# Recalibrated cost model and lead limits of the static attention schedule, a deeper ring of transposed probabilities, and PV gating by output part

A Trainium2 kernel in raw Bass, reviewed for correctness before it was run.

## The reference

~~~python
import numpy as np
import jax
import jax.numpy as jnp
def _softmax(x, axis=-1):
    return jax.nn.softmax(x, axis=axis)
def _gelu(x):
    return jax.nn.gelu(x, approximate=True)
def _silu(x):
    return jax.nn.silu(x)
def _sigmoid(x):
    return jax.nn.sigmoid(x)
def _layernorm(x, axis=-1, eps=1e-05):
    m = jnp.mean(x, axis=axis, keepdims=True)
    v = jnp.var(x, axis=axis, keepdims=True)
    return (x - m) / jnp.sqrt(v + eps)
def _scatter_add(tgt, idx, src, axis=0):
    return tgt.at[idx].add(src)
def _segment_sum(src, seg, n):
    return jax.ops.segment_sum(src, seg, n)
kernel_name = 'mk_adaln_d1_jaxref_r8_ba7110'
def setup_inputs(seed: int=0):
    np.random.seed(seed)
    _w = jnp.asarray
    def _L0_attn_setup():
        import jax, jax.numpy as jnp
        import numpy as np
        B, S, E = (2, 256, 128)
        H, D = (16, 64)
        def _attention(q, k, v):
            dtype = q.dtype
            logits = jnp.einsum('bqhd,bkhd->bhqk', q.astype(jnp.float32), k.astype(jnp.float32))
            logits = logits / jnp.sqrt(jnp.float32(q.shape[-1]))
            mask = jnp.tril(jnp.ones((q.shape[1], q.shape[1]), dtype=jnp.bool_))
            neg = jnp.asarray(-0.7 * jnp.finfo(logits.dtype).max, dtype=logits.dtype)
            logits = jnp.where(mask, logits, neg)
            probs = jax.nn.softmax(logits, axis=-1).astype(dtype)
            return jnp.einsum('bhqk,bkhd->bqhd', probs, v)
        key = jax.random.key(seed)
        k1, k2, k3 = jax.random.split(key, 3)
        x = jax.random.normal(k1, (B, S, E), dtype=jnp.float32)
        w_qkv = jax.random.normal(k2, (E, H, 3 * D), dtype=jnp.float32) * 0.01
        w_out = jax.random.normal(k3, (H, D, E), dtype=jnp.float32) * 0.01
        return {'x': x, 'w_qkv': w_qkv, 'w_out': w_out}
    _L0_attn_in = _L0_attn_setup()
    def _L0_ffn_setup():
        import jax, jax.numpy as jnp
        import numpy as np
        D_MODEL, D_FF, N_EXP = (128, 512, 8)
        key = jax.random.key(seed)
        ks = jax.random.split(key, 8)
        s = lambda fan_in: 1.0 / np.sqrt(fan_in)
        x = jax.random.normal(ks[0], (4, 256, D_MODEL), dtype=jnp.float32)
        Wr = jax.random.uniform(ks[1], (N_EXP, D_MODEL), jnp.float32, -s(D_MODEL), s(D_MODEL))
        br = jax.random.uniform(ks[2], (N_EXP,), jnp.float32, -s(D_MODEL), s(D_MODEL))
        W1 = jax.random.uniform(ks[3], (N_EXP, D_FF, D_MODEL), jnp.float32, -s(D_MODEL), s(D_MODEL))
        b1 = jax.random.uniform(ks[4], (N_EXP, D_FF), jnp.float32, -s(D_MODEL), s(D_MODEL))
        W2 = jax.random.uniform(ks[5], (N_EXP, D_MODEL, D_FF), jnp.float32, -s(D_FF), s(D_FF))
        b2 = jax.random.uniform(ks[6], (N_EXP, D_MODEL), jnp.float32, -s(D_FF), s(D_FF))
        return {'x': x, 'Wr': Wr, 'br': br, 'W1': W1, 'b1': b1, 'W2': W2, 'b2': b2}
    _L0_ffn_in = _L0_ffn_setup()
    _L0_c = _w((lambda *s: np.random.randn(*s).astype(np.float32) * 0.05)(1, 128))
    _L0_wmod = _w((lambda *s: np.random.randn(*s).astype(np.float32) * 0.05)(128, 6 * 128) * 128 ** (-0.5))
    _d = {'L0_attn_x': _L0_attn_in['x'], 'L0_attn_w_qkv': _L0_attn_in['w_qkv'], 'L0_attn_w_out': _L0_attn_in['w_out'], 'L0_ffn_Wr': _L0_ffn_in['Wr'], 'L0_ffn_br': _L0_ffn_in['br'], 'L0_ffn_W1': _L0_ffn_in['W1'], 'L0_ffn_b1': _L0_ffn_in['b1'], 'L0_ffn_W2': _L0_ffn_in['W2'], 'L0_ffn_b2': _L0_ffn_in['b2'], 'L0_c': _L0_c, 'L0_wmod': _L0_wmod}
    _x0 = _d['L0_attn_x']
    _d['L0_attn_x'] = jax.random.normal(jax.random.fold_in(jax.random.key(seed), 1), (1, 2048, 128), dtype=_x0.dtype)
    del _x0
    return _d
def reference(L0_attn_x, L0_attn_w_qkv, L0_attn_w_out, L0_ffn_Wr, L0_ffn_br, L0_ffn_W1, L0_ffn_b1, L0_ffn_W2, L0_ffn_b2, L0_c, L0_wmod):
    def _L0_attn_ref(x, w_qkv, w_out):
        import jax, jax.numpy as jnp
        import numpy as np
        B, S, E = (2, 256, 128)
        H, D = (16, 64)
        def _attention(q, k, v):
            dtype = q.dtype
            logits = jnp.einsum('bqhd,bkhd->bhqk', q.astype(jnp.float32), k.astype(jnp.float32))
            logits = logits / jnp.sqrt(jnp.float32(q.shape[-1]))
            mask = jnp.tril(jnp.ones((q.shape[1], q.shape[1]), dtype=jnp.bool_))
            neg = jnp.asarray(-0.7 * jnp.finfo(logits.dtype).max, dtype=logits.dtype)
            logits = jnp.where(mask, logits, neg)
            probs = jax.nn.softmax(logits, axis=-1).astype(dtype)
            return jnp.einsum('bhqk,bkhd->bqhd', probs, v)
        qkv = jnp.einsum('bse,ehd->bshd', x, w_qkv)
        q, k, v = jnp.split(qkv, 3, axis=-1)
        out = _attention(q, k, v)
        return jnp.einsum('bshd,hde->bse', out, w_out)
    def _L0_ffn_ref(x, Wr, br, W1, b1, W2, b2):
        import jax, jax.numpy as jnp
        import numpy as np
        D_MODEL, D_FF, N_EXP = (128, 512, 8)
        B, S, D = x.shape
        xf = x.reshape(-1, D)
        logits = xf @ Wr.T + br
        expert_idx = jnp.argmax(logits, axis=-1)
        h = jax.nn.relu(jnp.einsum('td,efd->etf', xf, W1) + b1[:, None, :])
        y = jnp.einsum('etf,edf->etd', h, W2) + b2[:, None, :]
        out = y[expert_idx, jnp.arange(xf.shape[0])]
        return out.reshape(B, S, D)
    x = L0_attn_x
    mod = (_silu(L0_c) @ L0_wmod).reshape(L0_c.shape[0], 6, 1, -1)
    sa, ca, ga, sb, cb, gb = (mod[:, 0], mod[:, 1], mod[:, 2], mod[:, 3], mod[:, 4], mod[:, 5])
    ga = (2 * (ga >= 0) - 1) * jnp.maximum(jnp.abs(ga), 0.25)
    gb = (2 * (gb >= 0) - 1) * jnp.maximum(jnp.abs(gb), 0.25)
    h = _layernorm(x, axis=-1) * (1 + ca) + sa
    x = x + ga * _L0_attn_ref(h, L0_attn_w_qkv, L0_attn_w_out)
    h = _layernorm(x, axis=-1) * (1 + cb) + sb
    x = x + gb * _L0_ffn_ref(h, L0_ffn_Wr, L0_ffn_br, L0_ffn_W1, L0_ffn_b1, L0_ffn_W2, L0_ffn_b2)
    return x
_drawn_inputs = setup_inputs
def setup_inputs(seed=0):
    import zlib
    import numpy as np
    out = dict(_drawn_inputs(seed))
    spreads = {}
    factors = {'L0_attn_w_qkv': 8.0,
     'L0_attn_w_out': 8.0,
     'L0_ffn_br': 3.139,
     'L0_ffn_b1': 8.0,
     'L0_ffn_b2': 8.0}
    for name, (base, spread) in spreads.items():
        noise = np.random.default_rng([zlib.crc32(name.encode()), seed]).standard_normal(out[name].shape)
        drawn = base * np.exp(spread * noise) if base else spread * noise
        out[name] = jnp.asarray(drawn.astype(out[name].dtype))
    for name, factor in factors.items():
        out[name] = (out[name] * factor).astype(out[name].dtype)
    return out
~~~

## The kernel before

This version passed the check below.

Parts that the change does not touch are left out, as marked.

~~~python
from collections import deque, namedtuple
from contextlib import ExitStack
import concourse.bass as bass
from concourse import mybir
ALU = mybir.AluOpType
ACT = mybir.ActivationFunctionType
AX = mybir.AxisListType
F32 = mybir.dt.float32
F32R = mybir.dt.float32r
I32 = mybir.dt.int32
P = 128
BANK = 512
RING = 4
TURN_BANKS = 3
QG = 256
PAIRS = 8
GROUPS = 8
CHUNKS = 4
PT_SLOTS = 12
PV_BATCH = 11
SCORE_LEAD = 1.4
SCORE_TILES = 20.0
TAKE_ACT = -400.0
TAKE_DVE = 0.0
ADD_DVE = 0.0
PROJ_LEAD = 1
NE = 8
SMALLS_AT = 60000.0
W_LAND = 9500.0
BLANK_ROWS = 7
LN_EPS = 1e-5
MASKED = -2.38e38
LOWEST = -3.4e38
MOD_MIN = 0.25
HOP = 60.0
DRAIN = 180.0
DOUBLING = 2400.0
PUT = 3600.0
GET = 4800.0
PUTS = 4
SQUARE = 32
NEVER = 1e18
Step = namedtuple("Step", "kind key bank use")
def tiles_of(g):
    return 2 * g + 2
def chunks(g):
    return (tiles_of(g) + 3) // 4
def piece(g, r, c):
    tiles = 2 * g + r // 2 + 1
    starts = list(range(0, tiles, BANK // P)) + [tiles]
    if tiles > 1 and tiles % (BANK // P) == 1:
        starts[-2] -= 1
    return starts[c] * P, (starts[c + 1] - starts[c]) * P
def parts_of(p):
    return [(0, 4), (4, 4), (8, 4), (12, 4)] if p < PAIRS - 1 else [(0, 4), (4, 4), (8, 4), (12, 2), (14, 2)]
def groups_of(p, i):
    first, n = parts_of(p)[i]
    return range(first // 2, (first + n) // 2)
def group_before(p, g, n=1):
    i = p * GROUPS + g - n
    return (i // GROUPS, i % GROUPS) if i >= 0 else None
class Plan:
    IN_RING = ("score", "out", "proj", "back", "small", "turn2", "route", "rank", "total", "wturn")
    EMPTIES = {"top": "score", "lo": "proj", "value": "proj", "add": "out", "resid": "back", "smalls": "small",
               "mod2": "turn2", "pick": "route", "slots": "rank", "ends": "total", "wtake": "wturn"}
    def __init__(self):
        groups = [(p, g) for p in range(PAIRS) for g in range(GROUPS)]
        scores = [(p, g, r, c) for p, g in groups for r in range(4) for c in range(chunks(g))]
        turns = [(p, g, j) for p, g in groups for j in range(tiles_of(g))]
        parts = [(p, c) for p in range(PAIRS) for c in range(CHUNKS)]
        splits = [(p, c, j) for p, c in parts for j in range(2)]
        norms = [(p, i) for p in range(PAIRS) for i in range(len(parts_of(p)))]
        ends = [(PAIRS - 1, i) for i in range(len(parts_of(PAIRS - 1)))]
        keys = dict(score=scores, turn=turns, pv=turns, out=norms,
                    proj=[(p, c, j) for p, c in parts for j in range(3)], back=ends,
                    top=scores, exp=[(p, g, r) for p, g in groups for r in range(4)], take=turns,
                    hi=splits, lo=splits, value=parts, sum=groups, norm=norms,
                    add=norms, resid=ends,
                    small=[(0, 0)], smalls=[(0, 0)], fresh=ends, turn2=ends, mod2=ends, route=ends, pick=ends,
# ... lines 80 to 82 left out
        self.number = {key: i for i, key in enumerate(turns)}
        self.total = {kind: len(of) for kind, of in keys.items()}
        self.ahead = {kind: deque(of) for kind, of in keys.items()}
        self.done = {}
        self.uses = {}
        self.emptied = {}
        self.taken = {}
        self.mode = ""
        self.pe, self.act, self.dve = [], [], []
        clock = {"pe": 0.0, "act": 0.0, "dve": 0.0}
        while any(self.ahead.values()):
            engine = min(clock, key=lambda e: clock[e])
            now = clock[engine]
            soon = {kind: self.ready(kind, self.ahead[kind][0]) for kind in self.KINDS[engine] if self.ahead[kind]}
            kind = self.choose_pe(now, soon) if engine == "pe" else self.choose(engine, now, soon)
            if kind is None:
                later = [t for t in soon.values() if now < t < NEVER] + [max(t, now + 5.0) for e, t in clock.items() if e != engine]
                clock[engine] = min(later)
                assert now < 1e8
                continue
            key = self.ahead[kind].popleft()
            clock[engine] = end = now + self.took(kind, key, engine)
            self.finish(kind, key, engine, end)
        self.span = max(clock.values())
        self.sp = self.transfers()
        self.last_score = self.bank_of("score", *scores[-1])
        self.ring_uses = [len(range(b, len(self.uses), RING)) for b in range(RING)]
    BY_PART = ("norm", "add", "resid", "fresh", "mod2", "pick")
    CLOSING = ("out", "back", "turn2", "route", "rank", "total")
    KINDS = dict(pe=("score", "turn", "pv", "out", "proj", "back", "small", "turn2", "route", "rank", "total", "wturn"),
                 act=("hi", "value", "take", "exp", "mod2", "wtake"),
                 dve=("norm", "sum", "lo", "add", "resid", "top", "take", "smalls", "fresh", "pick", "slots", "ends"))
    FIRST = dict(act=("hi", "value"), dve=("sum", "norm", "lo"))
    BIAS = dict(act=dict(take=TAKE_ACT), dve=dict(take=TAKE_DVE, add=ADD_DVE))
    def at(self, kind, *key):
        return self.done.get((kind, key), NEVER)
    def ring_free(self):
        u = len(self.uses)
        return self.emptied.get(u - RING, NEVER) if u >= RING else 0.0
    def ready(self, kind, key):
        at, p, g = self.at, key[0], key[1]
        if kind == "score":
            return max([self.ring_free(), at("lo", p, g // 2, 0)] +
                       [at("lo", p, c, 1) + DOUBLING for c in range(g // 2 + 1)])
        if kind == "turn":
            n = self.number[key]
            free = self.taken.get(n - TURN_BANKS, NEVER) if n >= TURN_BANKS else 0.0
            return max([free] + [at("exp", p, g, r) for r in range(0 if key[2] <= 2 * g else 2, 4)])
        if kind == "pv":
            past = group_before(p, g) if key[2] == 0 and g % 2 == 0 else None
            return max(at("take", *key), at("value", p, key[2] // 4), at("norm", past[0], past[1] // 2) if past else 0.0)
        if kind == "out":
            return max(at("norm", p, g), self.ring_free())
        if kind == "back":
            return max(at("add", p, g), self.ring_free())
        if kind == "proj":
            last = (("score", p - 1, 2 * g + 1, 3, chunks(2 * g + 1) - 1), ("score", p - 1, GROUPS - 1, 3, g),
                    ("pv", p - 1, GROUPS - 1, 4 * g + 3))[key[2]]
            return max(self.ring_free(), at(*last) if p else 0.0)
        if kind == "top":
            past = group_before(p, g, 2)
            k0, w = piece(g, key[2], key[3])
            behind = 0.0
            if past and k0 < tiles_of(past[1]) * P:
                behind = at("turn", past[0], past[1], min((k0 + w) // P, tiles_of(past[1])) - 1)
            return max(at("score", *key), behind)
        if kind == "exp":
            return at("top", p, g, key[2], chunks(g) - 1)
        if kind == "take":
            n = self.number[key]
            return max(at("turn", *key), at("pv", *self.turns[n - PT_SLOTS]) if n >= PT_SLOTS else 0.0)
        if kind == "sum":
            return max(at("exp", p, g, r) for r in range(4))
        if kind == "norm":
            last = groups_of(p, g)[-1]
            i = p * CHUNKS + min(g, CHUNKS - 1) - 2
            return max([self.got(p, last), at("pv", p, last, tiles_of(last) - 1)] +
                       ([at("out", i // CHUNKS, i % CHUNKS)] if i >= 0 else []))
        if kind == "value":
            return at("proj", p, g, 2)
        if kind == "small":
            return max(SMALLS_AT, self.ring_free())
        if kind == "fresh":
            return at("resid", p, g)
        if kind == "total":
            return max(at("pick", p, len(parts_of(p)) - 1), self.ring_free())
        if kind == "wturn":
            free = max(at("pv", p, GROUPS - 1, tiles_of(GROUPS - 1) - 1),
                       at("turn", p, GROUPS - 2, tiles_of(GROUPS - 2) - 1) + W_LAND,
                       at("score", p, GROUPS - 1, 3, chunks(GROUPS - 1) - 1) + W_LAND)
            return max(free, self.ring_free())
        if kind in self.IN_RING:
            return max(at({"turn2": "fresh", "route": "mod2", "rank": "pick"}[kind], *key), self.ring_free())
        return at({"hi": "proj", "lo": "hi", "add": "out", "resid": "back", "smalls": "small", "mod2": "turn2",
                   "pick": "route", "slots": "rank", "ends": "total", "wtake": "wturn"}[kind], *key)
    def get_from(self, p, g):
        before = p * CHUNKS + g // 2 - 2
        free = self.at("norm", before // CHUNKS, before % CHUNKS) if before >= 0 else 0.0
        return max(self.at("sum", p, g) + PUT, free)
    def got(self, p, g):
        return self.get_from(p, g) + GET
    def transfers(self):
        steps = []
        for p in range(PAIRS):
            for g in range(GROUPS):
                steps.append((self.at("sum", p, g), "put", (p, g)))
                steps.append((self.get_from(p, g), "get", (p, g)))
            if p + 1 < PAIRS:
                steps.append((self.at("lo", p, 1, 1) + HOP, "qkv_weights", (p + 1,)))
                steps.append((max(self.at("lo", p, 2, 1), self.at("out", p - 1, CHUNKS - 1) if p else 0.0) + HOP,
                              "out_weights", (p + 1,)))
        rows = (NE - 1) * PAIRS * GROUPS // 4 * P + (PAIRS * 2 + NE - 1) * P
        self.blanks = [(i, min(i + BLANK_ROWS, rows // P)) for i in range(0, rows // P, BLANK_ROWS)]
        quiet = [(p, g) for p in range(PAIRS - 1) for g in range(GROUPS - 4, GROUPS - 1)]
        for (p, g), rows in zip(quiet, self.blanks):
            steps.append((self.get_from(p, g) + HOP, "blank", rows))
        assert len(quiet) >= len(self.blanks)
        order = [Step(kind, key, 0, 0) for _, kind, key in sorted(steps)]
        begun = [0, 0]
        for s in order:
            if s.kind in ("put", "get"):
                begun[s.kind == "get"] += 1
                assert begun[0] - begun[1] <= PUTS
        return order
    def bank_of(self, kind, *key):
        u = self.uses[kind, key]
        return u % RING, u // RING
    def took(self, kind, key, engine):
        whole = kind in ("turn", "pv", "take") and key[2] <= 2 * key[1]
        if engine == "pe":
            columns = self.mode == "pv"
            if kind == "pv":
                return (432.0 if whole else 218.0) + (0.0 if columns else 142.0)
            switch = 97.0 if columns else 0.0
            if kind == "score":
                return 2 * (max(piece(*key[1:])[1], 2 * P) / 2.4 + 18.0) + switch + (0.0 if self.mode == "score" else 50.0)
            if kind == "turn":
                return (436.0 if whole else 218.0) + switch + (56.0 if columns else 0.0)
            if kind == "wturn":
                return (870.0 if key[1] >= NE else 436.0) + switch
            if kind == "proj":
                return 866.0 + switch
            n = 1.0 if kind in ("small", "total") else parts_of(key[0])[key[1]][1] / 4.0
            return n * {"out": 862.0, "back": 436.0, "small": 200.0, "turn2": 436.0, "route": 440.0,
                        "rank": 700.0, "total": 400.0}[kind] + switch
        if kind == "top":
            return piece(*key[1:])[1] / 0.96 + 245.0 + (165.0 if key[3] == chunks(key[1]) - 1 else 0.0)
        if kind == "exp":
            return 0.84 * (2 * key[1] + key[2] // 2 + 1) * P + 477.0
        if kind == "take":
            return 150.0 + (BANK if whole else QG) / (1.2 if engine == "act" else 0.96)
        n = parts_of(key[0])[key[1]][1] / 4.0 if kind in self.BY_PART else 1.0
        return {"hi": 1190.0, "lo": 1384.0, "value": 580.0, "sum": 360.0, "norm": 160.0 + 530.0 * n,
                "add": 160.0 + 590.0 * n, "resid": 500.0 + 1700.0 * n, "smalls": 200.0, "fresh": 2400.0 + 1030.0 * n,
                "mod2": 240.0 + 530.0 * n, "pick": 800.0 + 1000.0 * n, "slots": 1200.0, "ends": 3300.0,
                "wtake": 590.0}[kind]
    def finish(self, kind, key, engine, end):
        bank = use = 0
        if kind in self.IN_RING:
            u = self.uses[kind, key] = len(self.uses)
            bank, use = u % RING, u // RING
        self.done[kind, key] = end + HOP + (DRAIN if engine == "pe" else 0.0)
        if engine == "pe":
            self.mode = kind
        if kind == "take":
            self.taken[self.number[key]] = end + HOP
        if kind in self.EMPTIES:
            filled = key + (2,) if kind == "value" else key
            self.emptied[self.uses[self.EMPTIES[kind], filled]] = end + HOP
        {"pe": self.pe, "act": self.act, "dve": self.dve}[engine].append(Step(kind, key, bank, use))
    def choose(self, engine, now, soon):
        for kind in self.FIRST[engine]:
            if soon.get(kind, NEVER) <= now:
                return kind
        bias = self.BIAS[engine]
        able = [(t + bias.get(kind, 0.0), kind) for kind, t in soon.items() if t <= now]
        return min(able)[1] if able else None
    def tiles_to(self, place):
        if place >= NEVER:
            return NEVER
        p, g = divmod(int(place), GROUPS)
        return p * GROUPS * (GROUPS + 1) + g * (g + 1) + (place - int(place)) * tiles_of(g)
    def choose_pe(self, now, soon):
        def able(kind):
            return soon.get(kind, NEVER) <= now
        def place(kind, steps_in):
# ... lines 269 to 271 left out
            return key[0] * GROUPS + key[1] + steps_in(key)
        score_at = place("score", lambda k: (k[2] * chunks(k[1]) + k[3]) / (4.0 * chunks(k[1])))
        turn_at = place("turn", lambda k: k[2] / float(tiles_of(k[1])))
        waiting = 0
        for key in self.ahead["pv"]:
            if self.at("take", *key) > now:
                break
            waiting += 1
        due = NEVER
        if self.ahead["proj"]:
            p, c, _ = self.ahead["proj"][0]
            due = p * GROUPS + 2 * c - score_at
        early = score_at - turn_at < SCORE_LEAD and self.tiles_to(score_at) - self.tiles_to(turn_at) < SCORE_TILES
        order = [("pv", self.mode == "pv"), ("proj", due <= PROJ_LEAD), ("pv", waiting >= PV_BATCH),
                 ("out", True), ("back", True), ("rank", True), ("turn2", True), ("route", True), ("total", True),
                 ("small", True), ("score", early), ("turn", True), ("score", True), ("pv", True),
                 ("proj", due <= PROJ_LEAD + 2), ("wturn", True)]
        for kind, wanted in order:
            if wanted and able(kind):
                if kind == "wturn" and min(soon.get(k, NEVER) for k in self.CLOSING) < now + 500.0:
                    return None
                return kind
        return None
def adaln_block(nc, x, w_qkv, w_out, Wr, br, W1, b1, W2, b2, c_in, wmod, out):
    _, S, E = x.shape
    _, H, D3 = w_qkv.shape
    D = D3 // 3
    _, FF, _ = W1.shape
    T = S // P
    NC = S // BANK
    TPC = BANK // P
    FT = FF // P
    Q_SCALE = float(D) ** -0.5
    SLOTS = T + NE - 1
    CHOSEN = 4
    MEAN, RSTD, NUMBER, ROW = E, E + 1, E + 2, E + 3
    IN_SLOTS = 12
    NORMED = 4
    EARLY_STARTS = 4
    RSQRT_BITS, NEWTONS = float(0x5f3759df), 3
    B1_AT, B2_AT, W2_AT = FF, FF + FT, FF + FT + E
    EXPERT = W2_AT + FF
    assert E == P and D == 64 and Q_SCALE == 0.125 and FF == BANK
    plan = Plan()
    assert H == 2 * PAIRS and S == GROUPS * QG and NC == CHUNKS and W1.shape[0] == NE
    XROWS = (NE - 1) * S + SLOTS * P
    assert XROWS == P * plan.blanks[-1][1]
    with ExitStack() as ctx:
        def sb(name, shape, dt=F32):
            return ctx.enter_context(nc.sbuf_tensor(name, shape, dt))
        def sem(name):
            return ctx.enter_context(nc.semaphore(name))
# ... lines 324 to 328 left out
        probs = sb("probs", [P, 2, 4, S])
        pT = sb("pT", [P, PT_SLOTS, BANK])
        rinv_b = sb("rinv_b", [P, 2, BANK])
        oT = sb("oT", [P, 2, BANK])
        accT = sb("accT", [P, S])
        row_max = sb("row_max", [P, GROUPS, 4, 4])
# ... lines 335 to 338 left out
        ident = sb("ident", [P, P])
        causal = sb("causal", [P, BANK])
        after = probs[:].rearrange("p a r s -> p (a r s)")
        w2_rows = after[:, 0:NE * FF].rearrange("p (e f) -> p e f", e=NE)
        chosen = after[:, NE * FF:NE * FF + CHOSEN * W2_AT].rearrange("p (s c) -> p s c", s=CHOSEN)
        assert NE * EXPERT >= 4 * S and NE * FF + CHOSEN * W2_AT <= 4 * S
        b1_rows = sb("b1_rows", [NE * FT, P])
        wr_rows = sb("wr_rows", [NE, E])
# ... lines 347 to 391 left out
        PAD_E = NE // 2
# ... lines 393 to 404 left out
        spread_rows = nc.dram_tensor("spread_rows", [PAIRS * GROUPS, 4, P], F32).ap()
        x_sorted = nc.dram_tensor("x_sorted", [XROWS, ROW], F32).ap()
        with nc.sbuf_tensor("k_both", [P, NE * EXPERT], F32R) as k_both, \
                nc.sbuf_tensor("q_both", [P, 2, S], F32R) as q_both:
# ... lines 409 to 412 left out
        ps = ctx.enter_context(nc.psum_tensor("ps", [P, 8, BANK], F32))
# ... lines 414 to 492 left out
        def _(sp):
# ... lines 494 to 512 left out
            for s in plan.sp:
# ... lines 514 to 522 left out
                elif s.kind == "get":
# ... lines 524 to 526 left out
                    if part >= 2:
                        sp.wait_ge(o_ready, part - 1)
                    for h in range(2):
                        sp.dma_start(rinv_b[own_half(h), part % 2, QG * (g % 2):QG * (g % 2) + QG
                                            ].rearrange("p (u i) -> p u i", u=2),
                                     spread_rows[n:n + 1, h::2, :].broadcast_to([D, 2, P])
                                     ).then_inc(spread_in[part % 2 if n < PAIRS * GROUPS - 1 else 2], 16)
                elif s.kind == "qkv_weights":
                    if p >= 2:
# ... lines 536 to 566 left out
            for k in range(4):
                sp.wait_ge(y_stored[k], 16 * len(range(k, SLOTS, 4)))
        @block.gpsimd
        def _(pool):
# ... lines 571 to 576 left out
            nc.gpsimd.affine_select(out=ident[:], in_=ident[:], compare_op=ALU.not_equal, fill=1.0,
                                    base=0, pattern=[[-1, P]], channel_multiplier=1).then_inc(ident_made, 1)
            nc.gpsimd.affine_select(out=causal[:, BANK - P:], in_=causal[:, BANK - P:], compare_op=ALU.is_ge, fill=MASKED,
                                    base=0, pattern=[[-1, P]], channel_multiplier=1).then_inc(ident_made, 1)
            nc.gpsimd.memset(blank[:, 0:NUMBER], 0.0).then_inc(blank_made, 1)
# ... lines 582 to 594 left out
            for p in range(PAIRS):
                for c in range(NC):
                    k_bank, k_use = plan.bank_of("proj", p, c, 1)
                    pool.wait_ge(bank_free[k_bank], k_use + 1)
                    cols = slice(c * BANK, (c + 1) * BANK)
                    for h in range(2):
                        if h:
# ... lines 602 to 604 left out
                        elif p:
                            pool.wait_ge(k_doubled[NC - 1], 2 * p)
                        nc.gpsimd.tensor_copy(k_split[h][own_half(1 - h), :, cols],
                                              k_split[h][own_half(h), :, cols]).then_inc(k_doubled[c], 1)
            pool.wait_ge(k_doubled[NC - 1], 2 * PAIRS)
            def scatter(i):
                first, n = parts_of(PAIRS - 1)[i]
                pool.wait_ge(slots_ready, i + 1)
                for t in range(first, first + n):
                    pool.indirect_dma_start(x_sorted, bass.IndirectOffsetOnAxis(slot[:, t:t + 1], 0),
                                            x_sb[:, t, :], None).then_inc(scattered, 16)
            pool.wait_ge(blanked, 16 * len(plan.blanks))
            for i in range(len(parts_of(PAIRS - 1)) - 1):
                scatter(i)
            s_bank, s_use = plan.last_score
# ... lines 620 to 637 left out
            nc.gpsimd.iota(tile_starts, pattern=[[P, SLOTS]], base=0, channel_multiplier=0,
                           allow_small_or_imprecise_dtypes=True).then_inc(tables_made, 1)
            scatter(len(parts_of(PAIRS - 1)) - 1)
            for k in range(SLOTS):
                pool.wait_ge(y_taken, k + 1)
                numbers = tile_in[:, k % IN_SLOTS, NUMBER:ROW].bitcast(I32)
                pool.indirect_dma_start(out_rows, bass.IndirectOffsetOnAxis(numbers, 0), tile_y[:, k % 4, :], None,
                                        bounds_check=S - 1, oob_is_err=False).then_inc(y_stored[k % 4], 16)
        @block.tensor
        def _(pe):
# ... lines 648 to 652 left out
            def turn_tokens(base, tiles):
                for c in range(NC):
                    pe.wait_ge(norm_ready, base + c + 1)
                    if c >= 2:
# ... lines 657 to 661 left out
            turn_tokens(0, x_normed)
            pe.wait_ge(h_ready, NC)
            for s in plan.pe:
                p, g = s.key[0], s.key[1]
                if s.kind == "proj":
                    c, j = s.key[1], s.key[2]
                    if c == 0 and j == 0:
                        pe.wait_ge(w_in[p % 2], 48 * (p // 2) + 48)
                    if s.use:
                        pe.wait_ge(bank_free[s.bank], s.use)
                    if j < 2:
                        pe.matmul(ps_ring[:, s.bank, :], w_pair[:, p % 2, j, :], hT[:, c * BANK:(c + 1) * BANK],
                                  start=True, stop=True).then_inc(bank_full[s.bank], 1)
                    else:
                        for t in range(TPC):
                            m = pe.matmul(ps_ring[:, s.bank, P * t:P * t + P],
                                          hT[:, (TPC * c + t) * P:(TPC * c + t + 1) * P],
                                          w_pair[:, p % 2, 2, :], start=True, stop=True)
                        m.then_inc(bank_full[s.bank], 1)
                elif s.kind == "score":
                    r, c = s.key[2], s.key[3]
                    if g % 2 == 0 and r == 0 and c == 0:
                        pe.wait_ge(k_doubled[g // 2], 2 * p + 2)
                        q_bank, q_use = plan.bank_of("proj", p, g // 2, 0)
                        pe.wait_ge(bank_free[q_bank], q_use + 1)
                    if s.use:
                        pe.wait_ge(bank_free[s.bank], s.use)
                    k0, w = piece(g, r, c)
                    w = max(w, 2 * P)
                    q0 = (2 * g + r // 2) * P
                    for part in range(2):
                        m = pe.matmul(ps_ring[:, s.bank, 0:w], q_split[r % 2][:, q0:q0 + P],
                                      k_split[r % 2][:, part, k0:k0 + w], start=(part == 0), stop=(part == 1))
                    m.then_inc(bank_full[s.bank], 1)
                elif s.kind == "turn":
                    j, n = s.key[2], plan.number[s.key]
                    if j == 0:
                        pe.wait_ge(exp_done, 4 * (p * GROUPS + g) + 4)
                    if n >= TURN_BANKS:
                        pe.wait_ge(turn_taken[n % TURN_BANKS], n // TURN_BANKS)
                    for r in range(0 if j <= 2 * g else 2, 4):
                        m = pe.transpose(ps_turn[:, n % TURN_BANKS, P * r:P * r + P],
                                         probs[:, g % 2, r, j * P:j * P + P], ident[:])
                    m.then_inc(rows_turned, 1)
                elif s.kind == "pv":
                    j, n = s.key[2], plan.number[s.key]
                    if j == 0 and g % 2 == 0 and p + g:
                        pe.wait_ge(o_ready, p * NC + g // 2)
                    if j % TPC == 0:
                        v_bank, v_use = plan.bank_of("proj", p, j // TPC, 2)
                        pe.wait_ge(bank_free[v_bank], v_use + 1)
                    pe.wait_ge(turn_taken[n % TURN_BANKS], n // TURN_BANKS + 1)
                    u0 = 0 if j <= 2 * g else 1
                    o_half = QG * (g % 2)
                    turned = pT[:, n % PT_SLOTS, :].rearrange("p (u h i) -> p u h i", u=2, h=2)
                    for h in range(2):
                        m = pe.matmul(ps_o[D * h:D * h + D, o_half + P * u0:o_half + QG], v_sb[:, j, D * h:D * h + D],
                                      turned[:, u0:2, h, :], start=(j == 0), stop=(j == 2 * g + 1),
                                      skip_group_check=True)
                    m.then_inc(pv_done, 1)
                elif s.kind == "out":
                    i = s.key[1]
                    first, n = parts_of(p)[i]
                    half, width = first % TPC * P, n * P
                    if i == 0:
                        pe.wait_ge(wo_in[p % 2], 16 * (p // 2) + 16)
                    pe.wait_ge(o_ready, p * NC + i + 1)
                    if s.use:
                        pe.wait_ge(bank_free[s.bank], s.use)
                    pe.matmul(ps_ring[:, s.bank, 0:width], wo_pair[:, p % 2, :],
                              oT[:, (p * NC + first // TPC) % 2, half:half + width],
                              start=True, stop=True).then_inc(bank_full[s.bank], 1)
                elif s.kind == "back":
                    i = s.key[1]
                    first, n = parts_of(p)[i]
                    o_bank, o_use = plan.bank_of("out", p, i)
                    pe.wait_ge(bank_free[o_bank], o_use + 1)
                    pe.wait_ge(bank_free[s.bank], s.use)
                    for t in range(n):
                        m = pe.transpose(ps_ring[:, s.bank, P * t:P * t + P],
                                         accT[:, (first + t) * P:(first + t + 1) * P], ident[:])
# ... lines 743 to 749 left out
                elif s.kind == "turn2":
                    i = s.key[1]
                    first, n = parts_of(p)[i]
                    pe.wait_ge(norm_ready, NC + i + 1)
                    pe.wait_ge(bank_free[s.bank], s.use)
                    for t in range(n):
                        m = pe.transpose(ps_ring[:, s.bank, P * t:P * t + P], x_normed[:, first + t, :], ident[:])
                    m.then_inc(bank_full[s.bank], 1)
                elif s.kind == "route":
                    i = s.key[1]
                    first, n = parts_of(p)[i]
                    pe.wait_ge(sort_made, 3)
                    pe.wait_ge(br_in, 16)
# ... lines 763 to 773 left out
                elif s.kind == "rank":
                    i = s.key[1]
                    first, n = parts_of(p)[i]
                    pe.wait_ge(bank_free[s.bank], s.use)
                    if i:
# ... lines 779 to 790 left out
                elif s.kind == "total":
                    last = len(parts_of(p)) - 1
                    first, n = parts_of(p)[last]
                    pe.wait_ge(picked, last + 1)
                    pe.wait_ge(bank_free[s.bank], s.use)
# ... lines 796 to 819 left out
            for b in range(TURN_BANKS):
                pe.wait_ge(turn_taken[b], len(range(b, plan.total["turn"], TURN_BANKS)))
            pe.wait_ge(chosen_known, 1)
            def turn_tile(k):
# ... lines 824 to 856 left out
        def _(act):
            act.wait_ge(mod_in, 32)
            act.activation(c_exp[:], c_col[:], ACT.Exp, scale=-1.0).then_inc(c_exp_done, 1)
            def take_h(base, scale_col, bias_col):
                act.wait_ge(var_ready, 1)
                act.activation(std[:], var_eps[:], ACT.Sqrt).then_inc(sqrt_done, 1)
                act.wait_ge(mod_done, 1)
                for c in range(NC):
                    act.wait_ge(turn_full, base + c + 1)
                    act.activation(hT[:, c * BANK:(c + 1) * BANK], ps_two[:, c % 2, :], ACT.Identity,
# ... lines 867 to 869 left out
            for s in plan.act:
# ... lines 871 to 892 left out
                elif s.kind == "take":
                    j, n = s.key[2], plan.number[s.key]
                    act.wait_ge(rows_turned, n + 1)
                    if n >= PT_SLOTS:
                        act.wait_ge(pv_done, n - PT_SLOTS + 1)
                    lo = 0 if j <= 2 * g else QG
                    act.copy(pT[:, n % PT_SLOTS, lo:BANK],
                             ps_turn[:, n % TURN_BANKS, lo:BANK]).then_inc(turn_taken[n % TURN_BANKS], 1)
                elif s.kind == "mod2":
                    first, n = parts_of(p)[s.key[1]]
# ... lines 903 to 933 left out
        def _(dve):
# ... lines 935 to 943 left out
            dve.tensor_tensor(c_silu[:], c_rec[:], c_col[:], ALU.mult).then_inc(silu_done, 1)
            def take_stats(tiles, loads=None):
                for t in tiles:
                    if loads and t % TPC == 0:
# ... lines 948 to 953 left out
            def normalise():
                dve.tensor_scalar(var_eps[:], mean_var[:, :, 1], LN_EPS, None, ALU.add).then_inc(var_ready, 1)
                dve.wait_ge(var_ready, 1)
                dve.wait_ge(sqrt_done, 1)
# ... lines 958 to 993 left out
            for s in plan.dve:
                p, g = s.key[0], s.key[1]
                if s.kind == "lo":
                    c, j = s.key[1], s.key[2]
                    bank, use = plan.bank_of("proj", p, c, j)
                    dve.wait_ge(hi_ready, 2 * (p * NC + c) + j + 1)
                    cols = slice(c * BANK, (c + 1) * BANK)
                    for h in range(2):
# ... lines 1002 to 1010 left out
                elif s.kind == "top":
# ... lines 1012 to 1017 left out
                    if past and k0 < tiles_of(past[1]) * P and (r == 0 or (r == 2 and c == n - 1)):
                        over = min((k0 + w) // P, tiles_of(past[1])) - 1
                        dve.wait_ge(rows_turned, plan.number[past + (over,)] + 1)
                    row = probs[:, g % 2, r, k0:k0 + w]
                    highest = row_max[:, g, r, c:c + 1]
# ... lines 1023 to 1025 left out
                    else:
                        dve.tensor_tensor_reduce(row, ps_ring[:, bank, 0:w], causal[:, BANK - w:], 1.0, LOWEST,
                                                 ALU.add, ALU.max, highest).then_inc(bank_free[bank], 1)
                        dve.wait_ge(bank_free[bank], use + 1)
                        dve.tensor_reduce(neg_max[:, g, r:r + 1], row_max[:, g, r, 0:n], AX.X, ALU.max,
# ... lines 1031 to 1039 left out
                elif s.kind == "take":
                    j, n = s.key[2], plan.number[s.key]
                    dve.wait_ge(rows_turned, n + 1)
                    if n >= PT_SLOTS:
                        dve.wait_ge(pv_done, n - PT_SLOTS + 1)
                    lo = 0 if j <= 2 * g else QG
                    dve.tensor_copy(pT[:, n % PT_SLOTS, lo:BANK],
                                    ps_turn[:, n % TURN_BANKS, lo:BANK]).then_inc(turn_taken[n % TURN_BANKS], 1)
                elif s.kind == "norm":
                    c = s.key[1]
# ... lines 1050 to 1055 left out
                    else:
                        dve.wait_ge(spread_in[part % 2], 64 * (part // 2) + 16 * n)
                    if part >= 2:
                        o_bank, o_use = plan.bank_of("out", (part - 2) // NC, (part - 2) % NC)
                        dve.wait_ge(bank_full[o_bank], o_use + 1)
                    cols = slice(first % TPC * P, (first % TPC + n) * P)
                    dve.tensor_tensor(oT[:, part % 2, cols], ps_o[:, cols], rinv_b[:, part % 2, cols],
                                      ALU.mult).then_inc(o_ready, 1)
                elif s.kind == "add":
                    first, n = parts_of(p)[s.key[1]]
# ... lines 1066 to 1071 left out
                    else:
                        dve.scalar_tensor_tensor(out=part, in0=ps_ring[:, bank, 0:n * P], scalar=gate_a[:, 0:1],
                                                 in1=part, op0=ALU.mult, op1=ALU.add).then_inc(bank_free[bank], 1)
                elif s.kind == "resid":
                    first, n = parts_of(p)[s.key[1]]
# ... lines 1077 to 1202 left out
_INS = ['L0_attn_x', 'L0_attn_w_qkv', 'L0_attn_w_out', 'L0_ffn_Wr', 'L0_ffn_br', 'L0_ffn_W1', 'L0_ffn_b1',
        'L0_ffn_W2', 'L0_ffn_b2', 'L0_c', 'L0_wmod']
_OUTS = [((1, 2048, 128), 'float32')]
def kernel(**inputs):
# ... lines 1207 to 1212 left out
    for name in _INS:
        a = _np.ascontiguousarray(inputs[name])
        arrays[f"in_{name}_dram"] = a
        args.append(nc.dram_tensor(f"in_{name}_dram", a.shape, _mybir.dt.from_np(a.dtype), kind="ExternalInput").ap())
    for i, (shape, dtype) in enumerate(_OUTS):
        dt = _mybir.dt.from_np(_np.dtype(dtype))
        args.append(nc.dram_tensor(f"out_{i}_dram", shape, dt, kind="ExternalOutput").ap())
# ... lines 1220 to 1224 left out
~~~

## The change

The kernel's order of work on PE, ACT and DVE comes from a Python simulation, `Plan`. This version refits that simulation's instruction costs and retunes its policy: 16 `pT` slots, PV batches of 15, longer score and projection leads, and a stronger ACT preference for takes. The gate on the first PV matmul of an output part now follows `parts_of`, so the last pair's split final part is handled like every other part. The aim is a shorter span with unchanged arithmetic.

~~~diff
--- before.py
+++ after.py
@@ -15,16 +15,16 @@
 QG = 256
 PAIRS = 8
 GROUPS = 8
 CHUNKS = 4
-PT_SLOTS = 12
-PV_BATCH = 11
-SCORE_LEAD = 1.4
-SCORE_TILES = 20.0
-TAKE_ACT = -400.0
+PT_SLOTS = 16
+PV_BATCH = 15
+SCORE_LEAD = 1.6
+SCORE_TILES = 24.0
+TAKE_ACT = -1500.0
 TAKE_DVE = 0.0
 ADD_DVE = 0.0
-PROJ_LEAD = 1
+PROJ_LEAD = 2
 NE = 8
 SMALLS_AT = 60000.0
 W_LAND = 9500.0
 BLANK_ROWS = 7
@@ -128,10 +128,12 @@
             n = self.number[key]
             free = self.taken.get(n - TURN_BANKS, NEVER) if n >= TURN_BANKS else 0.0
             return max([free] + [at("exp", p, g, r) for r in range(0 if key[2] <= 2 * g else 2, 4)])
         if kind == "pv":
-            past = group_before(p, g) if key[2] == 0 and g % 2 == 0 else None
-            return max(at("take", *key), at("value", p, key[2] // 4), at("norm", past[0], past[1] // 2) if past else 0.0)
+            free = 0.0
+            if key[2] == 0 and p + g and min(groups_of(*self.part_of(p, g))) == g:
+                free = at("norm", *self.part_of(*group_before(p, g)))
+            return max(at("take", *key), at("value", p, key[2] // 4), free)
         if kind == "out":
             return max(at("norm", p, g), self.ring_free())
         if kind == "back":
             return max(at("add", p, g), self.ring_free())
@@ -178,8 +180,10 @@
     def get_from(self, p, g):
         before = p * CHUNKS + g // 2 - 2
         free = self.at("norm", before // CHUNKS, before % CHUNKS) if before >= 0 else 0.0
         return max(self.at("sum", p, g) + PUT, free)
+    def part_of(self, p, g):
+        return p, [i for i in range(len(parts_of(p))) if g in groups_of(p, i)][0]
     def got(self, p, g):
         return self.get_from(p, g) + GET
     def transfers(self):
         steps = []
@@ -211,27 +215,27 @@
         whole = kind in ("turn", "pv", "take") and key[2] <= 2 * key[1]
         if engine == "pe":
             columns = self.mode == "pv"
             if kind == "pv":
-                return (432.0 if whole else 218.0) + (0.0 if columns else 142.0)
-            switch = 97.0 if columns else 0.0
+                return (428.0 if whole else 215.0) + (0.0 if columns else 92.0)
+            switch = 50.0 if columns else 0.0
             if kind == "score":
-                return 2 * (max(piece(*key[1:])[1], 2 * P) / 2.4 + 18.0) + switch + (0.0 if self.mode == "score" else 50.0)
+                return 2 * (max(piece(*key[1:])[1], 2 * P) / 2.4 + 20.0) + switch
             if kind == "turn":
-                return (436.0 if whole else 218.0) + switch + (56.0 if columns else 0.0)
+                return (436.0 if whole else 218.0) + switch + (50.0 if columns else 0.0)
             if kind == "wturn":
                 return (870.0 if key[1] >= NE else 436.0) + switch
             if kind == "proj":
                 return 866.0 + switch
             n = 1.0 if kind in ("small", "total") else parts_of(key[0])[key[1]][1] / 4.0
             return n * {"out": 862.0, "back": 436.0, "small": 200.0, "turn2": 436.0, "route": 440.0,
                         "rank": 700.0, "total": 400.0}[kind] + switch
         if kind == "top":
-            return piece(*key[1:])[1] / 0.96 + 245.0 + (165.0 if key[3] == chunks(key[1]) - 1 else 0.0)
+            return piece(*key[1:])[1] / 0.96 + 78.0 + (190.0 if key[3] == chunks(key[1]) - 1 else 0.0)
         if kind == "exp":
-            return 0.84 * (2 * key[1] + key[2] // 2 + 1) * P + 477.0
+            return 0.834 * (2 * key[1] + key[2] // 2 + 1) * P + 290.0
         if kind == "take":
-            return 150.0 + (BANK if whole else QG) / (1.2 if engine == "act" else 0.96)
+            return (BANK if whole else QG) / 1.2 + 40.0 if engine == "act" else (BANK if whole else QG) / 0.96 + 70.0
         n = parts_of(key[0])[key[1]][1] / 4.0 if kind in self.BY_PART else 1.0
         return {"hi": 1190.0, "lo": 1384.0, "value": 580.0, "sum": 360.0, "norm": 160.0 + 530.0 * n,
                 "add": 160.0 + 590.0 * n, "resid": 500.0 + 1700.0 * n, "smalls": 200.0, "fresh": 2400.0 + 1030.0 * n,
                 "mod2": 240.0 + 530.0 * n, "pick": 800.0 + 1000.0 * n, "slots": 1200.0, "ends": 3300.0,
@@ -704,10 +708,11 @@
                                          probs[:, g % 2, r, j * P:j * P + P], ident[:])
                     m.then_inc(rows_turned, 1)
                 elif s.kind == "pv":
                     j, n = s.key[2], plan.number[s.key]
-                    if j == 0 and g % 2 == 0 and p + g:
-                        pe.wait_ge(o_ready, p * NC + g // 2)
+                    part = plan.part_of(p, g)
+                    if j == 0 and p + g and min(groups_of(*part)) == g:
+                        pe.wait_ge(o_ready, p * NC + part[1])
                     if j % TPC == 0:
                         v_bank, v_use = plan.bank_of("proj", p, j // TPC, 2)
                         pe.wait_ge(bank_free[v_bank], v_use + 1)
                     pe.wait_ge(turn_taken[n % TURN_BANKS], n // TURN_BANKS + 1)
~~~

## The check

The check is the build for the chip, then a run in the instruction-level simulator with its race detector on. The run must end, and the outputs must be finite and agree with the reference within bounds. The ways it can end:

A. it passes
B. a data race: two accesses to the same memory (SBUF, PSUM or DRAM) that nothing orders, a PSUM bank conflict among them
C. a semaphore race: a wait that different increments can meet, or an increment or clear that is not ordered with a wait and can change what the wait sees
D. deadlock or hang: instructions wait on each other for ever, whether the build finds the cycle, the simulator stops, or the run times out
E. NaN or inf turns up in an output or on the way
F. wrong values: finite, but they differ from the reference by more than the check allows
G. a read of memory that was never written or still holds another tile's data, or an access out of bounds
H. the build refuses the kernel: no space, an operand or instruction that the hardware rules do not allow, or a check of the builder such as low-precision accumulation
I. the chip stops the program with an error

## The review, before the run

The arithmetic is unchanged. What moves is the order on the in-order engines that follow the plan, SP included, one buffer size and one wait.

**New PV gate.** For pairs 0 to 6, `part_of` gives parts {0,1}, {2,3}, {4,5}, {6,7}. The wait `p * NC + part[1]` then equals the old `p * NC + g // 2`. For pair 7 the last parts are {6} and {7}. The new wait at (7,7,0) is 28+4 = 32, and `o_ready` reaches 32 exactly when norm (7,3) finishes (28 earlier norms plus four). Norm (7,3) reads `ps_o` columns 0:256 while group 7 writes 256:512 of the same bank, so this closes a possible bank conflict. Group 6 at pair 7 still waits for 31. For (p,0), `group_before` leads to norm (p-1,3), matching count `4p`.

**Does the gate make a cycle?** Norm (7,3) needs get (7,6), `pv` of group 6 and out (7,1). None needs a group 7 PV. `ready("pv")` models the same dependency, so PE order agrees with it. SP steps are sorted by plan times, and the plan puts (7,7,0) after get (7,6).

**pT ring.** Take n waits `pv_done >= n - PT_SLOTS + 1`, and slot, wait and plan all use `PT_SLOTS`. PV n waits `turn_taken[n % 3] >= n // 3 + 1`. Turn n+3 waits for take n, so ACT and DVE increments on one semaphore stay ordered. A half tile writes 256:512, and PV reads only `turned[:, 1:2]`, so the new slots are never read unwritten.

**Earlier projections.** `PROJ_LEAD` 2 allows proj (p+1,0,0) once at most 4 groups of score remain. By then score (p,3) has been issued, so lo (p,1,1) is done and the weights step precedes it on SP. Overwrites remain guarded:
- q waits for score (p-1,2c+1,3,last).
- k waits for score (p-1,7,3,c).
- v waits for pv (p-1,7,4c+3).

PE is in order, so `bank_full` of the projection covers the old readers.

**probs.** `top` waits on `rows_turned` two groups back. Tops run in fixed order on DVE, so a larger score lead cannot bypass that wait.

**Ring banks.** Every reuse waits `bank_free[s.bank] >= s.use`, with counts generated from the new plan. The `accT` chain across pairs passes through these waits as well.

**rinv_b and oT.** Get waits `o_ready >= part - 1`. Norm waits for out of part-2. Neither depends on the constants.

**PUTS assertion.** With PV stuck at (p,0,0), gets are allowed through group 1. Turns run at most 19 tiles ahead, into group 3, and `top` waits on `rows_turned` two groups back, which gives sums to about group 4. Outstanding puts are 2, 3 and 4, so three against a limit of 4.

**Accumulation flags.** `start=(j == 0)` clears the bank's bits, but PV order finishes each group before the next starts. Each head owns its own quadrants.

**Space: the least trusted place.** `pT` grows from 24 to 32 KiB per partition. `probs` is 64 KiB, `k_both` 36.1 and `q_both` 16. With `pT`, `accT`, `rinv_b`, `oT` and small tables the visible total is about 168 KiB. `x_sb`, `hT`, `v_sb` and the pair weights plausibly add 28, and `x_normed` 8 if it has its own storage. The Trainium skill's SBUF page gives about 208 KiB usable, so the fit depends on how the unseen tail buffers share storage. Weights already alias `probs`, which suggests sharing elsewhere.

A second risk is a wait in unseen closing code, such as the `if i:` in `rank`, that the plan does not model. Scores should be exhausted by the last closing parts, so a cycle there is unlikely.

Chances: A 0.64, B 0.09, C 0.03, D 0.07, E 0.01, F 0.02, G 0.02, H 0.11, I 0.01.

Forecast: A

## The result

The version passed the check. It also gave the right result on a Trainium2 chip.

## An earlier try

An earlier version of this change failed with a data race:

~~~text
PsumBankConflict: PSUM bank conflict (core 0): DVE READ(ps) and the earlier PE WRITE(ps) both use PSUM bank 7, partitions 0-31, and nothing orders them: the earlier instruction is PE instruction #4867 and engine DVE is only synchronized with PE instructions through #4856. Two engines may not access one 2048-byte PSUM bank within the same 32-partition quadrant at the same time, reads included and whether or not their bytes overlap (here partitions 0-63 on PE and 0-127 on DVE): the bank is one single-ported RAM per partition and the hardware does not arbitrate. On trn2 the NEFF runs to completion and NRT reports TRAINIUM_NC_ERROR_TYPE_PSUM_COLLISION (NRT_EXEC_COMPLETED_WITH_ERR, code 1004), a colliding read can return corrupted data and a colliding Activation or DVE write is mostly dropped; measured for every pairing of a PE write, an Activation read or write and a DVE read or write in one block, clean across quadrants and across banks. Order the two with a semaphore wait, or put them on different banks. (neuron-cc's scheduler fences such pairs, in a pass concourse does not run; Tile serializes the accesses to each PSUM bank.)
[cut]
~~~

From that version to this one:

~~~diff
--- before.py
+++ after.py
@@ -11,24 +11,24 @@
 P = 128
 BANK = 512
 RING = 4
 TURN_BANKS = 3
 QG = 256
 PAIRS = 8
 GROUPS = 8
 CHUNKS = 4
 PT_SLOTS = 16
-PV_BATCH = 14
+PV_BATCH = 15
 SCORE_LEAD = 1.6
-SCORE_TILES = 99.0
+SCORE_TILES = 24.0
 TAKE_ACT = -1500.0
 TAKE_DVE = 0.0
-ADD_DVE = 2000.0
+ADD_DVE = 0.0
 PROJ_LEAD = 2
 NE = 8
 SMALLS_AT = 60000.0
 W_LAND = 9500.0
 BLANK_ROWS = 7
 LN_EPS = 1e-5
 MASKED = -2.38e38
 LOWEST = -3.4e38
 MOD_MIN = 0.25
@@ -123,20 +123,22 @@
         at, p, g = self.at, key[0], key[1]
         if kind == "score":
             return max([self.ring_free(), at("lo", p, g // 2, 0)] +
                        [at("lo", p, c, 1) + DOUBLING for c in range(g // 2 + 1)])
         if kind == "turn":
             n = self.number[key]
             free = self.taken.get(n - TURN_BANKS, NEVER) if n >= TURN_BANKS else 0.0
             return max([free] + [at("exp", p, g, r) for r in range(0 if key[2] <= 2 * g else 2, 4)])
         if kind == "pv":
-            past = group_before(p, g) if key[2] == 0 and g % 2 == 0 else None
-            return max(at("take", *key), at("value", p, key[2] // 4), at("norm", past[0], past[1] // 2) if past else 0.0)
+            free = 0.0
+            if key[2] == 0 and p + g and min(groups_of(*self.part_of(p, g))) == g:
+                free = at("norm", *self.part_of(*group_before(p, g)))
+            return max(at("take", *key), at("value", p, key[2] // 4), free)
         if kind == "out":
             return max(at("norm", p, g), self.ring_free())
         if kind == "back":
             return max(at("add", p, g), self.ring_free())
         if kind == "proj":
             last = (("score", p - 1, 2 * g + 1, 3, chunks(2 * g + 1) - 1), ("score", p - 1, GROUPS - 1, 3, g),
                     ("pv", p - 1, GROUPS - 1, 4 * g + 3))[key[2]]
             return max(self.ring_free(), at(*last) if p else 0.0)
         if kind == "top":
@@ -173,18 +175,20 @@
             return max(free, self.ring_free())
         if kind in self.IN_RING:
             return max(at({"turn2": "fresh", "route": "mod2", "rank": "pick"}[kind], *key), self.ring_free())
         return at({"hi": "proj", "lo": "hi", "add": "out", "resid": "back", "smalls": "small", "mod2": "turn2",
                    "pick": "route", "slots": "rank", "ends": "total", "wtake": "wturn"}[kind], *key)
     def get_from(self, p, g):
         before = p * CHUNKS + g // 2 - 2
         free = self.at("norm", before // CHUNKS, before % CHUNKS) if before >= 0 else 0.0
         return max(self.at("sum", p, g) + PUT, free)
+    def part_of(self, p, g):
+        return p, [i for i in range(len(parts_of(p))) if g in groups_of(p, i)][0]
     def got(self, p, g):
         return self.get_from(p, g) + GET
     def transfers(self):
         steps = []
         for p in range(PAIRS):
             for g in range(GROUPS):
                 steps.append((self.at("sum", p, g), "put", (p, g)))
                 steps.append((self.get_from(p, g), "get", (p, g)))
             if p + 1 < PAIRS:
@@ -699,20 +703,21 @@
                         pe.wait_ge(exp_done, 4 * (p * GROUPS + g) + 4)
                     if n >= TURN_BANKS:
                         pe.wait_ge(turn_taken[n % TURN_BANKS], n // TURN_BANKS)
                     for r in range(0 if j <= 2 * g else 2, 4):
                         m = pe.transpose(ps_turn[:, n % TURN_BANKS, P * r:P * r + P],
                                          probs[:, g % 2, r, j * P:j * P + P], ident[:])
                     m.then_inc(rows_turned, 1)
                 elif s.kind == "pv":
                     j, n = s.key[2], plan.number[s.key]
-                    if j == 0 and g % 2 == 0 and p + g:
-                        pe.wait_ge(o_ready, p * NC + g // 2)
+                    part = plan.part_of(p, g)
+                    if j == 0 and p + g and min(groups_of(*part)) == g:
+                        pe.wait_ge(o_ready, p * NC + part[1])
                     if j % TPC == 0:
                         v_bank, v_use = plan.bank_of("proj", p, j // TPC, 2)
                         pe.wait_ge(bank_free[v_bank], v_use + 1)
                     pe.wait_ge(turn_taken[n % TURN_BANKS], n // TURN_BANKS + 1)
                     u0 = 0 if j <= 2 * g else 1
                     o_half = QG * (g % 2)
                     turned = pT[:, n % PT_SLOTS, :].rearrange("p (u h i) -> p u h i", u=2, h=2)
                     for h in range(2):
                         m = pe.matmul(ps_o[D * h:D * h + D, o_half + P * u0:o_half + QG], v_sb[:, j, D * h:D * h + D],
~~~

## Which parts matter

Each of these was run through the same check:

- the change without its part at lines 19 to 26 (from `PT_SLOTS = 12`) of the kernel before: passed the check
- the change without its part at lines 132 to 133 (from `past = group_before(p, g) if key[2] == 0 and g % 2 == 0 else None`) of the kernel before: passed the check
- the change without its part at lines 708 to 709 (from `if j == 0 and g % 2 == 0 and p + g:`) of the kernel before: passed the check

## Why

The place that mattered is the last pair's closing PV work. For pairs 0 to 6 each output part holds two groups. Its norm reads `ps_o` only after both have been accumulated, so the old gate, taken on even groups only, matched the parts.

`parts_of(7)` ends in `(12, 2), (14, 2)`, so groups 6 and 7 are separate parts. Norm (7,3) reads columns 0:256 of `ps_o` for group 6, while PV of group 7 writes columns 256:512 through `o_half = QG * (g % 2)`. The columns are disjoint, yet they share a bank and all quadrants. Under the old test `g % 2 == 0`, the PV of group 7 had no `o_ready` wait of its own.

The earlier try had that old gate and failed with "DVE READ(ps) and the earlier PE WRITE(ps) both use PSUM bank 7". The access shapes fit this pair: "partitions 0-63 on PE" matches the `h = 0` half of a PV matmul, and `0-127 on DVE` matches `ps_o[:, cols]`. With 4 ring banks and 3 turn banks, one bank remains for `ps_o`. The identification is an inference, since the message names no step.

In this version `part_of(7, 7)` is `(7, 4)`, and `pe.wait_ge(o_ready, p * NC + part[1])` waits for 28 + 4 = 32. `o_ready` rises once per norm: 28 times in pairs 0 to 6, then for (7,0) to (7,3). The value 32 therefore means norm (7,3) has read the bank. A wait for 31 would let group 7's PV start beside that read. A wait for 33 would never be met, because norm (7,4) needs group 7's PV first.

The wait adds no cycle. Norm (7,3) needs the transfer for group 6, PV of group 6 and out (7,1), and none of these needs PV of group 7. The plan's `free = at("norm", ...)` models the same dependency.

The leave-one-out runs qualify this. Leaving out the emitted wait passed, leaving out the plan's condition passed, and leaving out the constants passed. So with the other parts present, no single one of these is required.

Without the emitted wait, the plan's condition still puts PV (7,7,0) after norm (7,3) in the plan's times. It may then fall behind `out` (7,3), which itself waits `o_ready >= 32`; that order was not printed. Without the plan's condition, the emitted wait supplies the order directly.

Leaving out both gate parts with these constants was not run. The earlier try differs from this version in three constants as well as both gate parts. The runs thus do not settle whether the gate or the constants removed the error. By the code, the emitted wait is the part that holds under any schedule; the kernel before passed without either, so its order came from its schedule.

The deeper `pT` ring holds because the slot index, the waits on both taking engines and the plan's `take` rule all use `PT_SLOTS`. A literal 12 left in a `pv_done` wait would still have kept tiles from being overwritten, but it could have hung: the plan lets takes run 16 ahead of PV, so PE order may place a turn that waits for such a take before the PV that the take waits for. A slot index still taken modulo 12 beside waits for 16 would have let a take overwrite a tile before its PV read it.

The build also shows that 16 slots fit. The plan's assertion `begun[0] - begun[1] <= PUTS` held for the new order too. The refitted costs were not left out in any run.

## On a chip

The version gave the right result on a Trainium2 chip, as stated with the result. The Trainium skill's PSUM page says the hardware does not arbitrate bank collisions, and that near the edge of the overlap colliding reads can be wrong without an error. One correct chip run therefore does not by itself show that the accesses are ordered; that rests on the `o_ready` wait in the code and on the simulator's detector.

## The review in hindsight

The forecast was right. The deciding step was the count at the split part: "The new wait at (7,7,0) is 28+4 = 32, and `o_ready` reaches 32 exactly when norm (7,3) finishes", together with the remark that the columns differ while the bank is the same. The earlier try, which the review had not seen, failed with a conflict whose access shapes fit this pair.

The ranking of doubts was less good. The review called SBUF space the least trusted place and gave H more weight than B. The part that rewrote the gate was itself a sign that a bank conflict was the live hazard of a retuned schedule. The total of about 168 KiB already left some 40 KiB for buffers estimated at up to 36.

On the `PUTS` limit the review argued by hand. The assertion in `transfers` checks the real order at build, which is stronger than the estimate.

## What to carry to other kernels

When a schedule is retuned, look for pairs of accesses that only the old order kept apart, and give each an explicit wait. In PSUM check accesses by two engines by bank and 32-partition quadrant, since disjoint columns of one bank still conflict between them. Where one part of the work is split differently at the end of a loop, derive the gate from the same table as the split and count the semaphore value there. If leaving out either of two guards still passes, that does not show that both can go.
